# A change to a kernel

A Trainium2 kernel in raw Bass. Each change is traced through the code before it is run; then its result is given, and at the end why.

## The inputs

From the reference program:

~~~python
kernel_name = 'mk_xattn_seq_d2_seqx_r8_78e5ef'
~~~

The reference program's inputs, by name, type and shape:

~~~text
x: float32 [8, 256, 256]
ctx_2048: float32 [8, 1601, 256]
mask_Bx1xSxS2_ff0: float32 [8, 1, 256, 1601]
L0_xattn_Wq: float32 [256, 256]
L0_xattn_bq: float32 [256]
L0_xattn_Wk: float32 [256, 64]
L0_xattn_bk: float32 [64]
L0_xattn_Wv: float32 [256, 64]
L0_xattn_bv: float32 [64]
L0_xattn_Wo: float32 [256, 256]
L0_xattn_bo: float32 [256]
L0_xattn_gamma: float32 [256]
L0_xattn_beta: float32 [256]
L1_xattn_ln1_w: float32 [256]
L1_xattn_ln1_b: float32 [256]
L1_xattn_ln2_w: float32 [256]
L1_xattn_ln2_b: float32 [256]
L1_xattn_maa_x: float32 [256]
L1_xattn_maa_w1: float32 [256, 160]
L1_xattn_maa_w2: float32 [5, 32, 256]
L1_xattn_maa_stack: float32 [1, 5, 256]
L1_xattn_time_decay: float32 [256]
L1_xattn_td_w1: float32 [256, 64]
L1_xattn_td_w2: float32 [64, 256]
L1_xattn_u: float32 [32, 8, 1]
L1_xattn_Wr: float32 [256, 256]
L1_xattn_Wk: float32 [256, 256]
L1_xattn_Wv: float32 [256, 256]
L1_xattn_Wg: float32 [256, 256]
L1_xattn_Wo: float32 [256, 256]
L1_xattn_gn_w: float32 [256]
L1_xattn_gn_b: float32 [256]
L1_xattn_ffn_maa_k: float32 [256]
L1_xattn_ffn_maa_r: float32 [256]
L1_xattn_Wfk: float32 [256, 256]
L1_xattn_Wfr: float32 [256, 256]
L1_xattn_Wfv: float32 [256, 256]
~~~

## The kernel

This version passes the check below. Parts that the changes do not touch are left out, as marked.

~~~python
from contextlib import ExitStack
from math import prod
import concourse.bass as bass
from concourse import mybir
F32, BF16, I32 = mybir.dt.float32, mybir.dt.bfloat16, mybir.dt.int32
ACT, ALU, AX = mybir.ActivationFunctionType, mybir.AluOpType, mybir.AxisListType
P = 128
B, L, S, E = 8, 256, 1601, 256
NH, KV, HD = 32, 8, 8
G = NH // KV
EC, LC = E // P, L // P
NC = -(-S // P)
WIDTH = [min(P, S - P * c) for c in range(NC)]
NK = 4
PIECE = [(0, 401), (401, 400), (801, 400), (1201, 400)]
SCALE = float(HD) ** -0.5
# ... lines 17 to 22 stand in the diff
HEADROOM, LEAST = 45.0, 1e-30
GQ = 2
GROUPS = 2 * GQ
# ... lines 26 to 31 stand in the diff
T = TB * L
TC = T // P
NPAIR = B // TB
CHANNEL_VECTORS = ["bq", "ln1_w", "ln1_b", "ln2_w", "ln2_b", "maa_x", "s0", "s1", "s2", "s3", "s4",
                   "time_decay", "u", "gn_w", "gn_b", "ffn_maa_k", "ffn_maa_r"]
MIX_ORDER = [2, 1, 0, 3, 4]
# ... lines 38 to 44 stand in the diff
A_ROUNDS = [31, 32, 33, 34]
B_ROUNDS = [9, 10, 11, 12]
class Signal:
    def __init__(self, ctx, nc, name, per=1):
        self.sem, self.per = ctx.enter_context(nc.semaphore(name)), per
    def at(self, turn, k=None):
        return turn * self.per + (self.per if k is None else k)
# ... lines 52 to 66 left out
def build(nc, dram, out):
    ctx = ExitStack()
    with ctx:
        def sb(name, shape, dt=F32):
# ... lines 71 to 78 stand in the diff
        heads_up = sb("heads_up", [P, 32])
        heads_turned = sb("heads_turned", [P, 16])
        same = sb("same", [P, HD, 16])
        block = sb("block", [P, HD, 16])
        ones = sb("ones", [P, 1])
        w_kv = sb("w_kv", [P, EC, P])
        b_kv = sb("b_kv", [P, 1])
        w_q = sb("w_q", [P, EC, E])
        w_o = sb("w_o", [P, EC, E])
        chan = sb("chan", [P, len(CHANNEL_VECTORS), EC])
# ... lines 89 to 95 left out
        wsq = {n: sb("w_" + n, [P, EC, E]) for n in SQUARE_WEIGHTS}
# ... lines 97 to 100 left out
        ctx_t = sb("ctx_t", [P, EC, S])
        x_t = sb("x_t", [P, EC, L])
        kv32 = sb("kv32", [P, S])
        k_parts = sb("k_parts", [64, 3, S], BF16)
        k_rest = sb("k_rest", [64, S])
        q32 = sb("q32", [P, EC, L])
        q_parts = sb("q_parts", [P, 3, EC, L], BF16)
# ... lines 108 to 110 left out
        k_stack = [sb(f"k_stack{g}", [P, 2, S], BF16) for g in range(GQ)]
        q_stack = [sb(f"q_stack{g}", [P, 2, G, L], BF16) for g in range(GQ)]
# ... lines 113 to 128 left out
        partial_max = sb("partial_max", [P, 32, NK])
# ... lines 130 to 137 left out
        mix = sb("mix", [P, EC, L])
        h_a = sb("h_a", [P, L])
        h_b = sb("h_b", [32, L])
        tmp = [sb(f"tmp{n}", [P, EC, L]) for n in range(2)]
        xm = [sb(f"xm{n}", [P, EC, L]) for n in range(5)]
        td_h = sb("td_h", [64, L])
        k_c, r_c, g_c = (sb(n, [P, EC, L]) for n in ("k_c", "r_c", "g_c"))
        v_c = sb("v_c", [P, EC, L + 1])
        w_c = sb("w_c", [P, EC, L + 1])
        w_log = sb("w_log", [P, EC, L])
        vs = sb("vs", [P, HD, EC, L + 1])
# ... lines 149 to 157 left out
        raw_v, raw_g = xm[0], xm[1]
        psum = ctx.enter_context(nc.psum_tensor("psum", [P, 8, 512], F32))
        ps = [psum[:, 2 * s:2 * s + 2, :] for s in range(2)]
        po = psum[:, 4, :]
        def bank(n):
# ... lines 163 to 182 stand in the diff
        shift_turned = [sig(f"shift_turned{g}") for g in range(GQ)]
        shift_kept = [sig(f"shift_kept{g}") for g in range(GQ)]
        shift_split = [sig(f"shift_split{g}") for g in range(GQ)]
        shift_out = [sig(f"shift_out{g}", 16) for g in range(GQ)]
        shift_in = [sig(f"shift_in{g}", 32) for g in range(GQ)]
# ... lines 188 to 214 left out
        full_in = sig("full_in", 16 * GQ * NK)
        full_scored, full_reduced = sig("full_scored", GQ * UNITS), sig("full_reduced", GQ * UNITS)
        chunk_in = sig("chunk_in", 16 * STEPS)
# ... lines 218 to 243 stand in the diff
            for j in range(HD):
                p0 = 32 * (j % 4) + 16 * (j // 4)
                yield wsq["Wo"][p0:p0 + 16, :, :], wo_rows[j]
                yield gn[p0:p0 + 16, :, :], gn_rows[j][:, at_gn:at_gn + 2, :]
            yield first_rows[:, :, :, :], c["first_rows"]
            yield s_init[:, :, :, :], c["s_init"]
# ... lines 250 to 253 left out
        def _(sp):
            def load_ctx(a):
                src = dram["ctx_t"][a % B].rearrange("(c p) s -> p c s", p=P)
                for n, (at, w) in enumerate(PIECE):
                    sp.dma_start(ctx_t[:, :, at:at + w], src[:, :, at:at + w]).then_inc(ctx_in[n].sem, 16)
            def load_x_t(a):
                sp.dma_start(x_t[:, :, :], dram["x_t"][a % B].rearrange("(c p) l -> p c l", p=P)).then_inc(xt_in.sem, 16)
            def load_mask(a):
                sp.wait_ge(kv_proj.sem, kv_proj.at(a))
                sp.dma_start(ctx_t[:, :, :], dram["mask"][a % B].rearrange("(c p) s -> p c s", p=P))\
# ... lines 264 to 289 stand in the diff
                  .then_inc(shift_out[g].sem, 16)
            def shift_to_stack(n, g):
                sp.wait_ge(shift_out[g].sem, shift_out[g].at(n))
                src = shift_d[n % B, g].rearrange("t (u z k) l -> z t u (k l)", z=2, k=4)
                for half in range(2):
                    p0 = HALF * half + DOT
                    sp.dma_start(q_stack[g][p0:p0 + 3, :, :, :].rearrange("p t (u h) l -> p (t u) (h l)", u=2), src[half])\
                      .then_inc(shift_in[g].sem, 16)
            def load_x_rows(c):
                if c > 0:
                    sp.wait_ge(x0_ready.sem, x0_ready.at(c - 1))
                sp.dma_start(x_rows[:, :, :], dram["x"][c % B].rearrange("(c p) n -> p c n", p=P)).then_inc(x_in.sem, 16)
            def spread_v(c):
# ... lines 303 to 305 left out
                for j in range(HD):
                    p0 = 32 * (j % 4) + 16 * (j // 4)
                    src = v_c[p0:p0 + 16, :, :].rearrange("p e l -> p (e l)").rearrange("p (a n) -> p a n", a=1)
                    sp.dma_start(vs[:, j, :, :].rearrange("p e l -> p (e l)"), src.broadcast_to([16, HD, EC * (L + 1)]))\
# ... lines 310 to 315 left out
            def full_masks(n, g):
                for m, (at, w) in enumerate(PIECE):
                    before = g * UNITS + m * 32
                    sp.wait_ge(full_reduced.sem, full_reduced.at(n - B, before))
                    sp.dma_start(full_mask[:, :, 0:w],
                                 dram["mask"][n % B].rearrange("(c p) s -> p c s", p=P)[:, :, at:at + w])\
                      .then_inc(full_in.sem, 16)
            def chunk_masks(n, step):
                c = step % NC
                sp.wait_ge(scored.sem, scored.at(n, 2 * step))
                sp.dma_start(chunk_mask[:, :, 0:WIDTH[c]],
                             dram["mask"][n % B].rearrange("(c p) s -> p c s", p=P)[:, :, P * c:P * c + WIDTH[c]])\
                  .then_inc(chunk_in.sem, 16)
            def all_turns(lo, general):
                hi = lo + B
# ... lines 331 to 343 stand in the diff
                    sp.wait_ge(mask_seen.sem, mask_seen.at(lo))
                sp.wait_ge(kv_proj.sem, kv_proj.at(lo))
# ... lines 346 to 348 left out
                for it in range(lo, hi + 2):
                    f, a, b, c, d = elements(it, lo)
                    for step in range(STEPS):
                        if general and b is not None:
                            chunk_masks(b, step)
                        if step == 0:
                            if b is not None:
                                load_stacks(b, 1)
                            if c is not None:
                                load_x_rows(c)
                        if step == 8 and a is not None:
                            if it == lo and not general:
                                load_mask(a)
                            store_q_parts(a)
                            store_k_parts(a)
                        if step == 12 and d is not None and it <= hi:
# ... lines 365 to 379 left out
                        if step == 26 and a is not None:
                            load_stacks(a, 0)
# ... lines 382 to 385 left out
                            shift_to_stack(a, 0)
                        if step == 44 and f is not None and not general:
# ... lines 388 to 396 stand in the diff
            with sp.If(general > 0):
                store_out(B - 1)
# ... lines 399 to 406 left out
        def _(pool):
            n_link = [0]
            def link(ins):
                n_link[0] += 1
                ins.then_inc(pool_chained.sem, 1)
                pool.wait_ge(pool_chained.sem, n_link[0])
            def copy_v(n, g):
                src = v_st[:, :, 32 * g:32 * g + 32]
                nc.gpsimd.tensor_copy(v_aug[g][:, 0:NC - 1, :, 0:HD],
                                      src[:, 0:NC - 1, :].rearrange("p c (j d) -> p c j d", d=HD))\
                  .then_inc(v_copied[g].sem, 1)
                w = WIDTH[-1]
                nc.gpsimd.tensor_copy(v_aug[g][0:w, NC - 1, :, 0:HD],
                                      src[0:w, NC - 1, :].rearrange("p (j d) -> p j d", d=HD))\
                  .then_inc(v_copied[g].sem, 1)
            def split_k(a):
# ... lines 423 to 433 stand in the diff
                pool.wait_ge(q_out.sem, q_out.at(a - 1))
                nc.gpsimd.tensor_copy(q_parts[:, 0, :, :], q32[:, :, :]).then_inc(q_high.sem, 1)
                pool.wait_ge(q_high.sem, q_high.at(a))
                nc.gpsimd.tensor_tensor(q_rest[:, :, :], q32[:, :, :], q_parts[:, 0, :, :], ALU.subtract)\
                  .then_inc(q_r1.sem, 1)
                pool.wait_ge(q_r1.sem, q_r1.at(a))
                nc.gpsimd.tensor_copy(q_parts[:, 1, :, :], q_rest[:, :, :]).then_inc(q_mid.sem, 1)
                pool.wait_ge(q_mid.sem, q_mid.at(a))
                nc.gpsimd.tensor_tensor(q_parts[:, 2, :, :], q_rest[:, :, :], q_parts[:, 1, :, :], ALU.subtract)\
                  .then_inc(q_low.sem, 1)
            def root(c, n):
                pool.wait_ge(var_ready.sem, var_ready.at(c, n + 1))
                col = 0 if n == 0 else 1
                nc.gpsimd.tensor_tensor(rstd[:, :], moments[:, :, 1], eps[:, col:col + 1].broadcast_to([P, LC]), ALU.add)\
# ... lines 448 to 450 left out
            def add_bo(c):
                pool.wait_ge(x_in.sem, x_in.at(c))
                pool.wait_ge(late_in.sem, ALL_LATE)
                nc.gpsimd.tensor_tensor(x_rows[:, :, :], x_rows[:, :, :], rows[:, 0:1, :].broadcast_to([P, LC, E]), ALU.add)\
                  .then_inc(xb_ready.sem, 1)
            def mixed(c, n):
                pool.wait_ge(xxx_used.sem, xxx_used.at(c, n + 1))
                nc.gpsimd.tensor_tensor(xm[MIX_ORDER[n]][:, :, :], tmp[n % 2][:, :, :], xa[:, :, 1:L + 1], ALU.add)\
# ... lines 459 to 473 left out
            def prepare():
                pool.wait_ge(late_in.sem, ALL_LATE)
# ... lines 476 to 488 left out
                last.then_inc(prepared.sem, 1)
            def all_turns(lo):
                hi = lo + B
# ... lines 492 to 524 left out
            nc.gpsimd.memset(eps[:, 1:2], EPS1)
            nc.gpsimd.memset(minus_half[:, :], -0.5)
            nc.gpsimd.memset(ones[:, :], 1.0)
# ... lines 528 to 533 stand in the diff
            all_turns(0)
            pool.wait_ge(flagged.sem, 1)
            general = pool.value_load(flags[0:1, 0:1], min_val=0, max_val=1)
            with pool.If(general > 0):
                pool.wait_ge(out_stored.sem, out_stored.at(B - 1))
                all_turns(B)
# ... lines 540 to 558 stand in the diff
                    act.wait_ge(weighed.sem, turn_step - NP + 1)
                act.wait_ge(scored.sem, scored.at(b, 2 * step + t + 1))
                w = WIDTH[step % NC]
                nc.scalar.activation(probs[turn_step % NP][t][0:w, :, :], ps[t][0:w, :, :], ACT.Exp).then_inc(exped.sem, 1)
            def side(step, c, d):
                if d is not None:
                    if step == 2:
                        act.wait_ge(kk_done.sem, kk_done.at(d))
                        nc.scalar.activation(kk_relu[:, :, :], halves(7), ACT.Relu).then_inc(kk_relued.sem, 1)
                        act.wait_ge(kk_relued.sem, kk_relued.at(d))
                        nc.scalar.activation(kk_c[:, :, :], kk_relu[:, :, :], ACT.Square).then_inc(kk_ready.sem, 1)
                    if step == 0:
                        act.wait_ge(rr_done.sem, rr_done.at(d))
                        nc.scalar.activation(rr_tanh, halves(6), ACT.Tanh, scale=0.5).then_inc(rr_ready.sem, 1)
                if c is None:
                    return
                if step == 14:
                    act.wait_ge(h_done.sem, h_done.at(c))
                    nc.scalar.activation(h_a[:, :], bank(5)[:, 0:L], ACT.Tanh).then_inc(h_ready.sem, 1)
                    nc.scalar.activation(h_b[:, :], bank(5)[0:32, L:2 * L], ACT.Tanh).then_inc(h_ready.sem, 1)
                if step == 18:
                    act.wait_ge(td1_done.sem, td1_done.at(c))
                    nc.scalar.activation(td_h[:, :], bank(7)[0:64, 0:L], ACT.Tanh).then_inc(td1_ready.sem, 1)
                if step == 20:
                    act.wait_ge(td2_done.sem, td2_done.at(c))
                    for e in range(EC):
                        last = nc.scalar.activation(w_log[:, e, :], halves(6)[:, e, :], ACT.Exp, bias=vec("time_decay", e))
                    last.then_inc(w_log_ready.sem, 1)
                    act.wait_ge(w_log_ready.sem, w_log_ready.at(c))
                    act.wait_ge(cleared.sem, 1)
                    nc.scalar.activation(w_c[:, :, 1:L + 1], w_log[:, :, :], ACT.Exp, scale=-1.0).then_inc(w_ready.sem, 1)
                if step == 28:
                    act.wait_ge(g_done.sem, g_done.at(c))
                    nc.scalar.activation(g_tanh[:, :, :], halves(7), ACT.Tanh, scale=0.5).then_inc(gt_ready.sem, 1)
# ... lines 593 to 595 left out
                if step == 40:
                    act.wait_ge(o_var.sem, o_var.at(c))
                    nc.scalar.activation(std_o[:, :, :], halves(5), ACT.Sqrt, bias=eps[:, 1:2]).then_inc(std_ready.sem, 1)
            def all_turns(lo):
                project(lo)
                for it in range(lo, lo + B + 2):
                    f, a, b, c, d = elements(it, lo)
                    for step in range(STEPS):
                        if b is not None:
                            exp_tile(b, step, 0)
# ... lines 606 to 611 stand in the diff
            with act.If(general > 0):
                act.wait_ge(out_stored.sem, out_stored.at(B - 1))
                all_turns(B)
        @block_ctx.tensor
        def _(pe):
            def mm(dst, lhsT, rhs, start=True, stop=True):
                return nc.tensor.matmul(dst, lhsT, rhs, start=start, stop=stop)
            def project_kv(a, n, to):
                at, w = PIECE[n]
                pe.wait_ge(ctx_in[n].sem, ctx_in[n].at(a))
                for e in range(EC):
                    last = mm(bank(to)[:, 0:w], w_kv[:, e, :], ctx_t[:, e, at:at + w], e == 0, e == EC - 1)
                last.then_inc(kv_proj.sem, 1)
            def project_q(a, to):
                pe.wait_ge(xt_in.sem, xt_in.at(a))
                for m in range(EC):
                    for e in range(EC):
                        last = mm(halves(to)[:, m, :], w_q[:, e, P * m:P * m + P], x_t[:, e, :], e == 0, e == EC - 1)
                    last.then_inc(q_proj.sem, 1)
            def turn_v(a, part, to):
                pe.wait_ge(kv_biased.sem, kv_biased.at(a))
                chunks = range(8) if part == 0 else range(8, NC)
                for c in chunks:
                    w = WIDTH[c]
                    last = nc.tensor.transpose(bank(to)[0:w, 64 * (c % 8):64 * (c % 8) + 64], kv32[64:128, P * c:P * c + w],
                                               ident[64:128, 64:128])
                last.then_inc(v_turned.sem, 1)
            def sub_round(n, g, r):
                t, pair = r // 2, r % 2
                pe.wait_ge(stack_in[g].sem, stack_in[g].at(n))
                pe.wait_ge(sub_reduced[g].sem, sub_reduced[g].at(n, r))
                for u in range(4):
                    hd, lc = u // LC, u % LC
                    for half in range(2):
                        p0 = HALF * half
# ... lines 647 to 650 left out
            def full_rounds(n, g):
                base = g * UNITS
                pe.wait_ge(stack_in[g].sem, stack_in[g].at(n))
                for m, (at, w) in enumerate(PIECE):
                    pe.wait_ge(full_in.sem, full_in.at(n - B, 16 * (g * NK + m + 1)))
                    for u in range(32):
                        t, pair, half, hd, lc = u // 16, u // 8 % 2, u // 4 % 2, u // 2 % 2, u % 2
                        p0, dst = HALF * half, bank(6 + u % 2)[:, 0:w]
                        pe.wait_ge(full_reduced.sem, full_reduced.at(n - B, max(base + 32 * m + u - 1, 0)))
                        mm(dst, ident[:, :], full_mask[:, lc, 0:w], True, False)
                        mm(dst, q_stack[g][p0:p0 + DOT, t, 2 * pair + hd, P * lc:P * lc + P],
                           k_stack[g][p0:p0 + DOT, t, at:at + w], False, True).then_inc(full_scored.sem, 1)
            def turn_shift(n, g):
                pe.wait_ge(shift_neg[g].sem, shift_neg[g].at(n))
                mm(bank(6)[0:32, 0:P], neg_shift[:, :], ident[:, :]).then_inc(shift_turned[g].sem, 1)
            def score_tile(b, step, t, general):
# ... lines 667 to 669 left out
                if c == 0 and t == 0 and pair == 0:
                    pe.wait_ge(stack_in[g].sem, stack_in[g].at(b))
                    pe.wait_ge(shift_in[g].sem, shift_in[g].at(b))
                pe.wait_ge(exped.sem, max(tile - 1, 0))
                for half in range(2):
                    p0 = HALF * half
# ... lines 676 to 721 left out
            def gather(c, part):
                for j in range(4 * part, 4 * part + 4):
                    pe.wait_ge(y_ready.sem, y_ready.at(c, j + 1))
                    p0 = 32 * (j % 4)
# ... lines 726 to 771 left out
            def side(step, it, lo, general):
                f, a, b, c, d = elements(it, lo)
                if c is not None:
# ... lines 775 to 777 left out
                    elif step == 2:
                        pe.wait_ge(o_normed.sem, o_normed.at(c, 4))
                        if c == lo and not general:
                            pe.wait_ge(late_in.sem, ALL_LATE)
                            pe.wait_ge(prepared.sem, 1)
# ... lines 783 to 828 left out
                    elif step == 34:
                        if f is not None:
                            pe.wait_ge(kv_biased.sem, kv_biased.at(f, 2))
# ... lines 832 to 837 left out
                    elif step == 38:
                        pe.wait_ge(d_squared.sem, d_squared.at(c))
                        mm(bank(5), block[:, :, :], d_sq[:, :, :]).then_inc(o_var.sem, 1)
                    elif step == 44:
                        pe.wait_ge(og_ready.sem, og_ready.at(c))
                        if f is not None:
                            pe.wait_ge(kv_biased.sem, kv_biased.at(f, 3))
# ... lines 845 to 868 left out
                if b is not None:
# ... lines 870 to 883 left out
                    elif step == 42:
                        if c is not None:
                            pe.wait_ge(std_ready.sem, std_ready.at(c))
                        elif f is not None:
                            pe.wait_ge(kv_biased.sem, kv_biased.at(f, 2))
                        turn_output(b, 2, 5)
                if a is not None:
                    if it == lo and step in (2, 4):
                        for n in (step - 2, step - 1):
# ... lines 893 to 896 left out
                            else:
                                pe.wait_ge(kv_biased.sem, kv_biased.at(a, n - 1))
# ... lines 899 to 903 left out
                if c is not None:
# ... lines 905 to 911 left out
                    elif step == 28:
                        pe.wait_ge(rk_ready.sem, rk_ready.at(c))
                        mm(bank(6), same[:, :, :], rk[:, :, :]).then_inc(rk_summed.sem, 1)
                    elif step == 36:
# ... lines 916 to 920 left out
                        mm(bank(7), block[:, :, :], o_c[:, :, :]).then_inc(o_mean.sem, 1)
                if f is not None:
                    for n in range(NK):
# ... lines 924 to 927 left out
                        elif n == 1:
                            pe.wait_ge(kv_biased.sem, kv_biased.at(f, 1))
# ... lines 930 to 936 left out
                    if step == 46:
                        pe.wait_ge(kv_biased.sem, kv_biased.at(f))
# ... lines 939 to 948 stand in the diff
                pe.wait_ge(q_scaled.sem, q_scaled.at(a))
                pe.wait_ge(v_kept.sem, v_kept.at(a))
# ... lines 951 to 956 left out
            def all_turns(lo, general):
                first_projection(lo, general)
                for it in range(lo, lo + B + 2):
                    f, a, b, c, d = elements(it, lo)
                    for step in range(0, STEPS, 2):
# ... lines 962 to 984 left out
                            weigh(b, step - 1)
                        if it == B and step == 8 and not general:
# ... lines 987 to 996 stand in the diff
            with pe.If(general > 0):
                pe.wait_ge(out_stored.sem, out_stored.at(B - 1))
                all_turns(B, True)
        @block_ctx.vector
        def _(dve):
            n_link = [0]
            def link(ins):
                n_link[0] += 1
                ins.then_inc(chained.sem, 1)
                dve.wait_ge(chained.sem, n_link[0])
            def scale_q(a, at):
                dve.wait_ge(q_proj.sem, q_proj.at(a))
                if a > 0:
                    dve.wait_ge(q_low.sem, q_low.at(a - 1))
                for m in range(EC):
                    last = nc.vector.tensor_scalar(q32[:, m, :], halves(at)[:, m, :], vec("bq", m), SCALE, ALU.add, ALU.mult)
                last.then_inc(q_scaled.sem, 1)
            def bias_kv(f, n, at_bank):
                at, w = PIECE[n]
                dve.wait_ge(kv_proj.sem, kv_proj.at(f, n + 1))
                if n == 0:
                    dve.wait_ge(v_turned.sem, v_turned.at(f - 1))
                    dve.wait_ge(k_low.sem, k_low.at(f - 1))
                nc.vector.tensor_scalar(kv32[:, at:at + w], bank(at_bank)[:, 0:w], b_kv[:, 0:1], None, ALU.add)\
                  .then_inc(kv_biased.sem, 1)
# ... lines 1022 to 1032 left out
            def see_mask(a, lc):
                dve.wait_ge(mask_in.sem, mask_in.at(a))
                nc.vector.tensor_reduce(mask_max[:, a, lc:lc + 1], ctx_t[:, lc, :], AX.X, ALU.max,
                                        apply_absolute_value=True).then_inc(mask_seen.sem, 1)
# ... lines 1037 to 1041 left out
            def reduce_full(n, g):
# ... lines 1043 to 1049 left out
                nc.vector.tensor_reduce(row_max[:, :], partial_max[:, :, :], AX.X, ALU.max).then_inc(sub_reduced[g].sem, 4)
# ... lines 1051 to 1077 left out
            def keep_output(b, group):
                dve.wait_ge(weighed.sem, weighed.at(b, NC * (group + 1)))
                dve.wait_ge(o_turned.sem, o_turned.at(b, group))
                nc.vector.tensor_copy(o_raw[:, :], po).then_inc(o_kept.sem, 1)
# ... lines 1082 to 1136 left out
            def state_pass(c, j):
# ... lines 1138 to 1144 left out
                flat = vs[:, j, :, :].rearrange("p e l -> p (e l)")
                nc.vector.tensor_tensor_scan(flat, w_c[:, :, :].rearrange("p e l -> p (e l)"), flat, 0.0, ALU.mult, ALU.add)\
                  .then_inc(s_ready.sem, 1)
            def count_over():
                low = xn[:, :, :].rearrange("p c n -> p (c n)")
                link(nc.vector.tensor_scalar(low, r_den[:, :, :, :].rearrange("p b g n -> p (b g n)"), LEAST, None, ALU.is_lt))
                nc.vector.tensor_reduce(over[:, 0:1], low, AX.X, ALU.max)
                link(nc.vector.tensor_reduce(over[:, 1:2], mask_max[:, :, :], AX.XY, ALU.max))
# ... lines 1153 to 1161 left out
            def write_out(d):
                dve.wait_ge(rr_ready.sem, rr_ready.at(d))
                dve.wait_ge(ff_done.sem, ff_done.at(d))
                nc.vector.scalar_tensor_tensor(ff, rr_tanh, 1.0, halves(6), ALU.add, ALU.mult).then_inc(ff_used.sem, 1)
                dve.wait_ge(ff_used.sem, ff_used.at(d))
                if d > 0:
                    dve.wait_ge(out_stored.sem, out_stored.at(d - 1))
# ... lines 1169 to 1193 stand in the diff
                        for n in range(NK):
                            bias_kv(a, n, KV_SECOND[n])
# ... lines 1196 to 1198 left out
                        if not general:
                            see_mask(a, 0)
                            see_mask(a, 1)
                    if c is not None:
# ... lines 1203 to 1205 left out
                        nc.vector.tensor_copy(attn_t[:, :, :], halves(5)).then_inc(attn_kept.sem, 1)
                    if it > lo and a is not None:
                        keep_v(a, 0, 6)
                        if not general:
                            see_mask(a, 0)
                    if c is not None:
                        dve.wait_ge(xb_ready.sem, xb_ready.at(c))
                        dve.wait_ge(wo_done.sem, wo_done.at(c))
                        nc.vector.tensor_tensor(x0[:, :, :], halves(5), x_rows[:, :, :], ALU.add).then_inc(x0_ready.sem, 1)
                        dve.wait_ge(x0_ready.sem, x0_ready.at(c))
                        row_moments(x0, c, 0)
                        link(scaled_rows(x0, x0, c, 0))
                        link(nc.vector.tensor_tensor(x0[:, :, :], x0[:, :, :], rows[:, 1:2, :].broadcast_to([P, LC, E]), ALU.mult))
# ... lines 1219 to 1248 left out
                    if c is not None:
# ... lines 1250 to 1255 left out
                        nc.vector.tensor_copy(v_c[:, :, 1:L + 1], halves(6)).then_inc(v_ready.sem, 1)
# ... lines 1257 to 1259 left out
                        nc.vector.tensor_copy(k_c[:, :, :], halves(5)).then_inc(k_ready.sem, 1)
# ... lines 1261 to 1266 left out
                    if c is not None:
# ... lines 1268 to 1270 left out
                        nc.vector.tensor_copy(r_c[:, :, :], halves(6)).then_inc(r_ready.sem, 1)
# ... lines 1272 to 1307 left out
                    if c is not None:
                        dve.wait_ge(gathered.sem, gathered.at(c))
                        dve.wait_ge(bonus_ready.sem, bonus_ready.at(c))
                        nc.vector.tensor_tensor(o_c[:, :, :], halves(5), bonus[:, :, :], ALU.add).then_inc(o_ready.sem, 1)
                    if a is not None:
                        split_shift(a, 0)
                    if c is not None:
                        dve.wait_ge(o_ready.sem, o_ready.at(c))
                        dve.wait_ge(o_mean.sem, o_mean.at(c))
                        nc.vector.tensor_tensor(d_c[:, :, :], o_c[:, :, :], halves(7), ALU.subtract).then_inc(d_ready.sem, 1)
# ... lines 1318 to 1322 left out
                    if c is not None:
                        dve.wait_ge(d_ready.sem, d_ready.at(c))
                        dve.wait_ge(std_ready.sem, std_ready.at(c))
                        link(nc.vector.reciprocal(std_o[:, :, :], std_o[:, :, :]))
                        link(nc.vector.tensor_tensor(o_c[:, :, :], d_c[:, :, :], std_o[:, :, :], ALU.mult))
# ... lines 1328 to 1330 left out
                        link(last)
# ... lines 1332 to 1335 left out
                    if c is not None:
                        dve.wait_ge(x1_done.sem, x1_done.at(c))
                        nc.vector.tensor_tensor(x1[:, :, :], halves(6), x0[:, :, :], ALU.add).then_inc(x1_ready.sem, 1)
# ... lines 1339 to 1342 left out
                    if c is not None:
                        scaled_rows(xn, x1, c, 2).then_inc(xn2_ready.sem, 1)
                        dve.wait_ge(xt2_turned.sem, xt2_turned.at(c))
# ... lines 1346 to 1359 stand in the diff
            general = dve.value_load(flags[0:1, 0:1], min_val=0, max_val=1)
            with dve.If(general > 0):
                dve.wait_ge(out_stored.sem, out_stored.at(B - 1))
                all_turns(B, True)
def kernel(**inputs):
# ... lines 1365 to 1402 left out
    dram = {n: nc.dram_tensor("in_" + n, v.shape, _mybir.dt.from_np(v.dtype), kind="ExternalInput").ap()
# ... lines 1404 to 1408 left out
~~~

## The check

Each version is built for the chip and then run in the instruction-level simulator with its race detector on. The run must end, and the outputs must be finite and agree with the reference within bounds. A version can fail by a data race, a semaphore race, a deadlock, NaN or inf, wrong values, a read of memory that it has not written, or a refusal by the build. The simulator fills memory that was never written with NaN and refuses most reads of bytes that still belong to an earlier tile. The race detector takes semaphore waits and drains, with what follows from them, as order. Queue order serves between TensorE's matmuls and transposes, except in the row-tile case below; on another engine it does not order a compute instruction's write after an earlier compute instruction's read, whatever the distance. It also counts as data races, when nothing orders them, two engines on one PSUM bank and 32-partition quadrant, reads included; two matmuls from different row tiles of one tiling mode into one bank and quadrant; and two Pool instructions in which different Q7 cores both read or both write the same 16 partitions, the cores being counted from each operand's start partition. A wait on an engine's compute instruction covers its earlier compute instructions. Most reads of SBUF or PSUM bytes last written under another tensor's name are refused, padding included.

## Change 1, to the kernel above

~~~diff
--- before.py
+++ after.py
@@ -17,6 +17,7 @@
 EPS0, EPS1 = 1e-6, 1e-5
 Q_PARTS = (0, 1, 2, 0, 1, 0)
 K_PARTS = (0, 0, 0, 1, 1, 2)
+RUNS = [(0, 3), (3, 2), (5, 1)]
 NR = len(Q_PARTS)
 DOT = NR * HD
 HALF = 64
@@ -26,6 +27,7 @@
 STEPS = GROUPS * NC
 TILES = 2 * STEPS
 HALF_STEPS = STEPS // GQ
+SPLIT = [(0, 801), (801, 800)]
 NP = 3
 UNITS = 32 * NK
 TB = 2
@@ -38,7 +40,7 @@
 SQUARE_WEIGHTS = ["Wr", "Wk", "Wv", "Wg", "Wo", "Wfk", "Wfr", "Wfv"]
 DIVIDED = (NC + 1, 3 * NC + 1)
 LIGHT = (2, 8, 10, 18, 38, 42, 48)
-KV_FIRST = (7, 5, 7, 5)
+KV_FIRST = (0, 1, 2, 3)
 KV_SECOND = (5, 6, 5, 6)
 KV_BANK = (5, 5, 6, 7)
 KV_STEP = [30, 32, 40, 40]
@@ -71,8 +73,8 @@
             return ctx.enter_context(nc.sbuf_tensor(name, shape, dt))
         def sig(name, per=1):
             return Signal(ctx, nc, name, per)
-        k_st_d = nc.dram_tensor("k_stacked", [B, KV, NR, HD, S], BF16).ap()
-        q_st_d = nc.dram_tensor("q_stacked", [B, NH, NR, HD, L], BF16).ap()
+        k_st_d = nc.dram_tensor("k_stacked", [B, NR, KV, HD, S], BF16).ap()
+        q_st_d = nc.dram_tensor("q_stacked", [B, NH, 3, HD, L], BF16).ap()
         shift_d = nc.dram_tensor("shift_stacked", [B, GQ, 3, 32, P], BF16).ap()
         ident = sb("ident", [P, P])
         heads = sb("heads", [P, 32])
@@ -163,20 +165,22 @@
             return psum[:, n, :]
         def halves(n):
             return psum[:, n, :].rearrange("p (c l) -> p c l", c=2)
-        early_in, late_in = sig("early_in", 16 * 5), sig("late_in")
-        cleared, prepared, acc_cleared, v_ones = sig("cleared"), sig("prepared"), sig("acc_cleared"), sig("v_ones")
+        early_in, early_q, late_in = sig("early_in", 16 * 2), sig("early_q", 16 * 3), sig("late_in")
+        cleared, cleared_up = sig("cleared"), sig("cleared_up")
+        prepared, acc_cleared, v_ones, warmed = sig("prepared"), sig("acc_cleared"), sig("v_ones"), sig("warmed")
         chained, pool_chained = sig("chained"), sig("pool_chained")
         ctx_in = [sig(f"ctx_in{n}", 16) for n in range(NK)]
         xt_in, x_in, mask_in = sig("xt_in", 16), sig("x_in", 16), sig("mask_in", 16)
         kv_proj, kv_biased = sig("kv_proj", NK), sig("kv_biased", NK)
         q_proj, q_scaled = sig("q_proj", EC), sig("q_scaled")
         k_high, k_r1, k_mid, k_low = sig("k_high"), sig("k_r1"), sig("k_mid"), sig("k_low")
+        first_high, first_r1, first_mid = sig("first_high", 2), sig("first_r1", 2), sig("first_mid", 2)
         q_high, q_r1, q_mid, q_low = sig("q_high"), sig("q_r1"), sig("q_mid"), sig("q_low")
-        k_out, q_out = sig("k_out", 16 * NR), sig("q_out", 16 * NR * EC)
+        k_out, q_out = sig("k_out", 16 * len(RUNS)), sig("q_out", 16 * 3 * EC)
         v_turned, v_kept = sig("v_turned", 2), sig("v_kept", 2)
         v_copied = [sig(f"v_copied{g}", 2) for g in range(GQ)]
         mask_seen = sig("mask_seen", LC)
-        stack_in = [sig(f"stack_in{g}", 64) for g in range(GQ)]
+        stack_in = [sig(f"stack_in{g}", 16 * 2 * (2 + len(RUNS))) for g in range(GQ)]
         sub_scored = [sig(f"sub_scored{g}", 4) for g in range(GQ)]
         sub_reduced = [sig(f"sub_reduced{g}", 4) for g in range(GQ)]
         shift_neg = [sig(f"shift_neg{g}") for g in range(GQ)]
@@ -218,26 +222,42 @@
         def vec(name, c):
             n = CHANNEL_VECTORS.index(name)
             return chan[:, n, c:c + 1]
+        def split_turn(a):
+            return a - 1 - a // B
+        def load_stack_half(eng, n, g, half):
+            k0, p0 = 4 * g + 2 * half, HALF * half
+            for t in range(2):
+                eng.dma_start(k_stack[g][p0:p0 + DOT, t, :], k_st_d[n % B, :, k0 + t])\
+                  .then_inc(stack_in[g].sem, 16)
+            for r0, m in RUNS:
+                lo, hi = p0 + HD * r0, p0 + HD * (r0 + m)
+                eng.dma_start(q_stack[g][lo:hi, :, :, :].rearrange("p t h l -> p (t h) l"),
+                              q_st_d[n % B][4 * k0:4 * k0 + 8, 0:m].rearrange("h r d l -> (r d) h l"))\
+                  .then_inc(stack_in[g].sem, 16)
+        def store_queries(eng, a):
+            for m in range(3):
+                for c in range(EC):
+                    eng.dma_start(q_st_d[a % B][16 * c:16 * c + 16, m], q_parts[:, m, c, :]).then_inc(q_out.sem, 16)
         def elements(it, lo):
             return [n if lo <= n < lo + B else None for n in (it + 2, it + 1, it, it - 1, it - 2)]
         def late_loads():
             c = dram
-            yield heads[:, :], c["heads"]
-            for m in range(HD):
-                yield heads_turned[16 * m:16 * m + 16, :], c["ident"][0:16, 0:16]
             yield w_o[:, :, :], c["L0_xattn_Wo"].rearrange("(c p) n -> p c n", p=P)
             for n, name in enumerate(["L0_xattn_bo", "L0_xattn_gamma", "L0_xattn_beta"]):
                 yield rows[:, n, :], c[name].rearrange("(a n) -> a n", a=1).broadcast_to([P, E])
             yield w1[:, :, :], c["L1_xattn_maa_w1"].rearrange("(c p) n -> p c n", p=P)
+            for n in ["Wr", "Wk", "Wfk", "Wfr", "Wfv"]:
+                yield wsq[n][:, :, :], c[n + "_t"].rearrange("(c p) n -> p c n", p=P)
+            yield raw_v[:, :, :], c["Wv_t"].rearrange("(c p) n -> p c n", p=P)
+            yield raw_g[:, :, :], c["Wg_t"].rearrange("(c p) n -> p c n", p=P)
+            yield heads[:, :], c["heads"]
+            for m in range(HD):
+                yield heads_turned[16 * m:16 * m + 16, :], c["ident"][0:16, 0:16]
             for f in range(4):
                 yield w2[32 * f:32 * f + 32, :], c["L1_xattn_maa_w2"][f]
             yield w2_last[:, :], c["L1_xattn_maa_w2"][4]
             yield td1[:, :, :], c["L1_xattn_td_w1"].rearrange("(c p) n -> p c n", p=P)
             yield td2[:, :], c["L1_xattn_td_w2"]
-            for n in ["Wr", "Wk", "Wfk", "Wfr", "Wfv"]:
-                yield wsq[n][:, :, :], c[n + "_t"].rearrange("(c p) n -> p c n", p=P)
-            yield raw_v[:, :, :], c["Wv_t"].rearrange("(c p) n -> p c n", p=P)
-            yield raw_g[:, :, :], c["Wg_t"].rearrange("(c p) n -> p c n", p=P)
             wo_rows = c["Wo_t"].rearrange("(c h j) n -> j h c n", c=EC, j=HD)
             gn_rows = c["chan"].rearrange("(h j) n c -> j h n c", j=HD)
             at_gn = CHANNEL_VECTORS.index("gn_w")
@@ -264,26 +284,21 @@
                   .then_inc(mask_in.sem, 16)
             def store_k_parts(a):
                 sp.wait_ge(k_low.sem, k_low.at(a))
-                for r, n in enumerate(K_PARTS):
-                    sp.dma_start(k_st_d[a % B][:, r], k_parts[:, n, :]).then_inc(k_out.sem, 16)
+                for r0, m in RUNS:
+                    src = k_parts[:, K_PARTS[r0], :].rearrange("p (a s) -> p a s", a=1)
+                    sp.dma_start(k_st_d[a % B, r0:r0 + m].rearrange("r k d s -> (k d) r s"), src.broadcast_to([64, m, S]))\
+                      .then_inc(k_out.sem, 16)
             def store_q_parts(a):
                 sp.wait_ge(q_low.sem, q_low.at(a))
-                for r, n in enumerate(Q_PARTS):
-                    for c in range(EC):
-                        sp.dma_start(q_st_d[a % B][16 * c:16 * c + 16, r], q_parts[:, n, c, :]).then_inc(q_out.sem, 16)
-            def load_stacks(n, g):
+                store_queries(sp, a)
+            def load_stacks(n, g, halves=(0, 1)):
                 if n > 0:
                     sp.wait_ge(scored.sem, scored.at(n - 1, TILES // GQ * (g + 1)))
                     sp.wait_ge(sub_reduced[g].sem, sub_reduced[g].at(n - 1))
                 sp.wait_ge(k_out.sem, k_out.at(n))
                 sp.wait_ge(q_out.sem, q_out.at(n))
-                for half in range(2):
-                    k0, p0 = 4 * g + 2 * half, HALF * half
-                    sp.dma_start(k_stack[g][p0:p0 + DOT, :, :],
-                                 k_st_d[n % B][k0:k0 + 2].rearrange("k r d s -> (r d) k s")).then_inc(stack_in[g].sem, 16)
-                    sp.dma_start(q_stack[g][p0:p0 + DOT, :, :, :].rearrange("p t h l -> p (t h) l"),
-                                 q_st_d[n % B][4 * k0:4 * k0 + 8].rearrange("h r d l -> (r d) h l"))\
-                      .then_inc(stack_in[g].sem, 16)
+                for half in halves:
+                    load_stack_half(sp, n, g, half)
             def shift_to_dram(n, g):
                 sp.wait_ge(shift_split[g].sem, shift_split[g].at(n))
                 sp.dma_start(shift_d[n % B, g].rearrange("t m l -> m t l"), shift_parts[:, :, :])\
@@ -331,13 +346,18 @@
                 load_ctx(lo)
                 load_x_t(lo)
                 if not general:
-                    load_mask(lo)
+                    sp.dma_start(w_q[:, :, :], dram["L0_xattn_Wq"].rearrange("(c p) n -> p c n", p=P))\
+                      .then_inc(early_q.sem, 16)
+                    sp.dma_start(chan[:, :, :], dram["chan"]).then_inc(early_q.sem, 16)
+                    sp.dma_start(ident[:, :], dram["ident"]).then_inc(early_q.sem, 16)
                     sp.wait_ge(cleared.sem, 1)
+                    sp.wait_ge(cleared_up.sem, 1)
                 store_k_parts(lo)
-                store_q_parts(lo)
-                load_stacks(lo, 0)
+                load_stacks(lo, 0, (0,))
                 if general:
                     full_masks(lo, 0)
+                else:
+                    load_mask(lo)
                 shift_to_dram(lo, 0)
                 shift_to_stack(lo, 0)
                 if not general:
@@ -388,9 +408,6 @@
                             load_mask(f)
             sp.dma_start(w_kv[:, :, :], dram["w_kv"].rearrange("(c p) n -> p c n", p=P)).then_inc(early_in.sem, 16)
             sp.dma_start(b_kv[:, :], dram["b_kv"]).then_inc(early_in.sem, 16)
-            sp.dma_start(w_q[:, :, :], dram["L0_xattn_Wq"].rearrange("(c p) n -> p c n", p=P)).then_inc(early_in.sem, 16)
-            sp.dma_start(chan[:, :, :], dram["chan"]).then_inc(early_in.sem, 16)
-            sp.dma_start(ident[:, :], dram["ident"]).then_inc(early_in.sem, 16)
             all_turns(0, False)
             sp.wait_ge(flagged.sem, 1)
             general = sp.value_load(flags[0:1, 0:1], min_val=0, max_val=1)
@@ -423,11 +440,11 @@
                 pool.wait_ge(kv_biased.sem, kv_biased.at(a))
                 pool.wait_ge(k_out.sem, k_out.at(a - 1))
                 nc.gpsimd.tensor_copy(k_parts[:, 0, :], kv32[0:64, :]).then_inc(k_high.sem, 1)
-                pool.wait_ge(k_high.sem, k_high.at(a))
+                pool.wait_ge(k_high.sem, k_high.at(split_turn(a)))
                 nc.gpsimd.tensor_tensor(k_rest[:, :], kv32[0:64, :], k_parts[:, 0, :], ALU.subtract).then_inc(k_r1.sem, 1)
-                pool.wait_ge(k_r1.sem, k_r1.at(a))
+                pool.wait_ge(k_r1.sem, k_r1.at(split_turn(a)))
                 nc.gpsimd.tensor_copy(k_parts[:, 1, :], k_rest[:, :]).then_inc(k_mid.sem, 1)
-                pool.wait_ge(k_mid.sem, k_mid.at(a))
+                pool.wait_ge(k_mid.sem, k_mid.at(split_turn(a)))
                 nc.gpsimd.tensor_tensor(k_parts[:, 2, :], k_rest[:, :], k_parts[:, 1, :], ALU.subtract).then_inc(k_low.sem, 1)
             def split_q(a):
                 pool.wait_ge(q_scaled.sem, q_scaled.at(a))
@@ -528,6 +545,11 @@
             for g in range(GQ):
                 last = nc.gpsimd.memset(v_aug[g][:, :, :, HD:HD + 1], 1.0)
             last.then_inc(v_ones.sem, 1)
+            pool.wait_ge(v_ones.sem, 1)
+            link(nc.gpsimd.memset(k_stack[1][32:64, :, :], 1.0))
+            link(nc.gpsimd.memset(q_stack[1][32:64, :, :, :], 0.0))
+            link(nc.gpsimd.memset(k_stack[1][96:128, :, :], 1.0))
+            nc.gpsimd.memset(q_stack[1][96:128, :, :, :], 0.0).then_inc(cleared_up.sem, 1)
             pool.wait_ge(ctx_in[NK - 1].sem, ctx_in[NK - 1].at(0))
             for dst, src in late:
                 pool.dma_start(dst, src).then_inc(late_in.sem, 16)
@@ -540,19 +562,39 @@
         @block_ctx.scalar
         def _(act):
             def project(a):
+                turn = a // B
                 act.wait_ge(early_in.sem, early_in.at(0))
-                for n, (at, w) in enumerate(PIECE):
+                def biased(n):
+                    at, w = PIECE[n]
                     act.wait_ge(kv_proj.sem, kv_proj.at(a, n + 1))
                     nc.scalar.activation(kv32[:, at:at + w], bank(KV_FIRST[n])[:, 0:w], ACT.Identity, bias=b_kv[:, 0:1])\
                       .then_inc(kv_biased.sem, 1)
-                act.wait_ge(kv_biased.sem, kv_biased.at(a))
-                nc.scalar.activation(k_parts[:, 0, :], kv32[0:64, :], ACT.Copy).then_inc(k_high.sem, 1)
+                def high(h):
+                    at, w = SPLIT[h]
+                    act.wait_ge(kv_biased.sem, kv_biased.at(a, 2 * h + 2))
+                    nc.scalar.activation(k_parts[:, 0, at:at + w], kv32[0:64, at:at + w], ACT.Copy).then_inc(first_high.sem, 1)
+                def mid(h):
+                    at, w = SPLIT[h]
+                    act.wait_ge(first_r1.sem, first_r1.at(turn, h + 1))
+                    nc.scalar.activation(k_parts[:, 1, at:at + w], k_rest[:, at:at + w], ACT.Copy).then_inc(first_mid.sem, 1)
+                biased(0)
+                biased(1)
+                high(0)
+                biased(2)
+                mid(0)
+                biased(3)
+                high(1)
+                mid(1)
                 act.wait_ge(q_scaled.sem, q_scaled.at(a))
                 nc.scalar.activation(q_parts[:, 0, :, :], q32[:, :, :], ACT.Copy).then_inc(q_high.sem, 1)
-                act.wait_ge(k_r1.sem, k_r1.at(a))
-                nc.scalar.activation(k_parts[:, 1, :], k_rest[:, :], ACT.Copy).then_inc(k_mid.sem, 1)
                 act.wait_ge(q_r1.sem, q_r1.at(a))
                 nc.scalar.activation(q_parts[:, 1, :, :], q_rest[:, :, :], ACT.Copy).then_inc(q_mid.sem, 1)
+                act.wait_ge(q_low.sem, q_low.at(a))
+                store_queries(act, a)
+                act.wait_ge(cleared.sem, 1)
+                act.wait_ge(k_out.sem, k_out.at(a))
+                act.wait_ge(q_out.sem, q_out.at(a))
+                load_stack_half(act, a, 0, 1)
             def exp_tile(b, step, t):
                 turn_step = b * STEPS + step
                 if t == 0 and turn_step >= NP:
@@ -606,6 +648,7 @@
                             exp_tile(b, step, 1)
                         side(step, c, d)
             act.wait_ge(v_ones.sem, 1)
+            nc.scalar.activation(partial_max[:, 0, 0:1], ones[:, :], ACT.Exp).then_inc(warmed.sem, 1)
             all_turns(0)
             act.wait_ge(flagged.sem, 1)
             general = act.value_load(flags[0:1, 0:1], min_val=0, max_val=1)
@@ -939,10 +982,13 @@
                         project_q(f, 7)
             def first_projection(a, general):
                 for n in range(NK):
-                    if n >= 2:
-                        pe.wait_ge(kv_biased.sem, kv_biased.at(a, n - 1))
                     project_kv(a, n, KV_FIRST[n])
+                pe.wait_ge(early_q.sem, early_q.at(0))
                 project_q(a, 6)
+                if a == 0:
+                    pe.wait_ge(cleared.sem, 1)
+                    zeros = vs[:, 0:2, :, :].rearrange("p j e l -> p (j e l)")
+                    mm(po, zeros[:, 0:P], zeros[:, P:P + 512]).then_inc(acc_cleared.sem, 1)
                 pe.wait_ge(kv_biased.sem, kv_biased.at(a))
                 turn_v(a, 0, 5)
                 turn_v(a, 1, 7)
@@ -987,10 +1033,7 @@
                             pe.wait_ge(over_counted.sem, 1)
                             mm(psum[0:1, 4, 0:1], over[:, 2:3], ones[:, :]).then_inc(over_summed.sem, 1)
             pe.wait_ge(early_in.sem, early_in.at(0))
-            pe.wait_ge(cleared.sem, 1)
             pe.wait_ge(v_ones.sem, 1)
-            zeros = vs[:, 0:2, :, :].rearrange("p j e l -> p (j e l)")
-            mm(po, zeros[:, 0:P], zeros[:, P:P + 512]).then_inc(acc_cleared.sem, 1)
             all_turns(0, False)
             pe.wait_ge(flagged.sem, 1)
             general = pe.value_load(flags[0:1, 0:1], min_val=0, max_val=1)
@@ -1169,25 +1212,35 @@
                 nc.vector.scalar_tensor_tensor(y_out[:, :, :], ff, 0.5, x1[:, :, :], ALU.mult, ALU.add)\
                   .then_inc(out_ready.sem, 1)
             def all_turns(lo, general):
+                def rest(h):
+                    at, w = SPLIT[h]
+                    dve.wait_ge(first_high.sem, first_high.at(lo // B, h + 1))
+                    nc.vector.tensor_tensor(k_rest[:, at:at + w], kv32[0:64, at:at + w], k_parts[:, 0, at:at + w],
+                                            ALU.subtract).then_inc(first_r1.sem, 1)
+                def low(h):
+                    at, w = SPLIT[h]
+                    dve.wait_ge(first_mid.sem, first_mid.at(lo // B, h + 1))
+                    return nc.vector.tensor_tensor(k_parts[:, 2, at:at + w], k_rest[:, at:at + w], k_parts[:, 1, at:at + w],
+                                                   ALU.subtract)
+                rest(0)
+                low(0)
+                rest(1)
                 scale_q(lo, 6)
-                dve.wait_ge(k_high.sem, k_high.at(lo))
-                nc.vector.tensor_tensor(k_rest[:, :], kv32[0:64, :], k_parts[:, 0, :], ALU.subtract).then_inc(k_r1.sem, 1)
+                low(1).then_inc(k_low.sem, 1)
                 dve.wait_ge(q_high.sem, q_high.at(lo))
                 nc.vector.tensor_tensor(q_rest[:, :, :], q32[:, :, :], q_parts[:, 0, :, :], ALU.subtract).then_inc(q_r1.sem, 1)
-                dve.wait_ge(k_mid.sem, k_mid.at(lo))
-                nc.vector.tensor_tensor(k_parts[:, 2, :], k_rest[:, :], k_parts[:, 1, :], ALU.subtract).then_inc(k_low.sem, 1)
                 dve.wait_ge(q_mid.sem, q_mid.at(lo))
                 nc.vector.tensor_tensor(q_parts[:, 2, :, :], q_rest[:, :, :], q_parts[:, 1, :, :], ALU.subtract)\
                   .then_inc(q_low.sem, 1)
                 keep_v(lo, 0, 5)
                 keep_v(lo, 1, 7)
-                if not general:
-                    see_mask(lo, 0)
-                    see_mask(lo, 1)
                 for r in range(4):
                     reduce_step(lo, 0, r, general)
                 negate_shift(lo, 0)
                 split_shift(lo, 0)
+                if not general:
+                    see_mask(lo, 0)
+                    see_mask(lo, 1)
                 for it in range(lo, lo + B + 2):
                     f, a, b, c, d = elements(it, lo)
                     if it == lo and a is not None:
@@ -1346,14 +1399,13 @@
                         token_differences(c, 0, 7, "ln2_w", "ln2_b")
                         shift_mix(xr2, "ffn_maa_r", xr2_ready)
                         shift_mix(xk2, "ffn_maa_k", xk2_ready)
-            for g in range(GQ):
-                for p0 in (32, 96):
-                    nc.vector.memset(k_stack[g][p0:p0 + 32, :, :], 1.0)
-                    nc.vector.memset(q_stack[g][p0:p0 + 32, :, :, :], 0.0)
+            for p0 in (32, 96):
+                nc.vector.memset(k_stack[0][p0:p0 + 32, :, :], 1.0)
+                nc.vector.memset(q_stack[0][p0:p0 + 32, :, :, :], 0.0)
             nc.vector.memset(w_c[:, :, 0:1], 0.0)
             nc.vector.memset(v_c[:, :, 0:1], 0.0)
             nc.vector.memset(vs[:, 0:2, :, :], 0.0).then_inc(cleared.sem, 1)
-            dve.wait_ge(early_in.sem, early_in.at(0))
+            dve.wait_ge(early_q.sem, early_q.at(0))
             all_turns(0, False)
             dve.wait_ge(flagged.sem, 1)
             nc.vector.memset(idle[:, :], 0.0)
~~~

### Trace

1. The hunks in order.
- `RUNS`, `SPLIT` added; `KV_FIRST` becomes banks 0 to 3.
- `k_st_d` becomes [B, NR, KV, HD, S]; `q_st_d` keeps 3 parts.
- New signals `early_q`, `cleared_up`, `warmed`, `first_high/r1/mid`; `early_in` 32, `k_out` 48, `q_out` 96, `stack_in` 160.
- New `split_turn`, `load_stack_half`, `store_queries`; `late_loads` reordered.
- SP: broadcast K stores; prologue loads `w_q`, `chan`, `ident` on `early_q`, waits `cleared_up`, loads only half 0, moves `load_mask`.
- Pool: `split_k` waits use `split_turn`; four memsets of `k_stack[1]`, `q_stack[1]`.
- ACT: `project` splits K in two column ranges, stores queries, loads half 1; an Exp into `partial_max`.
- PE: wait removed in `first_projection`, `early_q` wait added, zero matmul into `po` moved.
- DVE: `rest`/`low`; `see_mask` moved; memsets of group 0 only; waits `early_q`.

2. Do the totals match? `early_in`: two DMAs, 32. `early_q`: three, 48. `k_out`: three runs, 48. `q_out`: 3 × 2 DMAs, 96. `stack_in`: per half 2 + 3 DMAs, two halves, 160 = 16·2·5. For element `lo`, group 0, SP gives 80 and ACT 80; `sub_round` waits for the full 160. `late_loads` yields the same entries. All agree.

3. Is the stacked layout the same? K: run (0,3) takes `K_PARTS[0]`=0, (3,2) takes `K_PARTS[3]`=1, (5,1) takes `K_PARTS[5]`=2, giving 0,0,0,1,1,2. Q: runs read parts 0:3, 0:2, 0:1, giving 0,1,2,0,1,0 = `Q_PARTS`, at partitions p0+0..23, 24..39, 40..47. `(k d)` merges with strides 8S and S; `(r d)` in `q_st_d` with 8L and L. `k_st_d[n % B, :, k0 + t]` is [6, 8, S] against 48 partitions, r-major as before; the passing `q_st_d[...][16 * c:16 * c + 16, r]` store had that three-against-two form with [16, 8, L]. The broadcast is on the source, which the Trainium skill, "DMA: Bandwidth & Descriptors", permits; each destination element is named once. The layout holds.

4. Does `split_turn` count right? `k_high` is now raised only by Pool. a=1: turn 0, wait 1. a=7: turn 6, wait 7. a=9: 9−1−1=7, wait 8, the eighth Pool split, as 8 is done by ACT and DVE. `k_low` still gets one increment for every element, from `low(1)` for `lo` and from Pool's `split_k` for the others. Counts are consistent.

5. Is the K split chain ordered? `high(0)` waits `kv_biased` 2 (columns 0..800), `rest(0)` waits `first_high` 1, `mid(0)` waits `first_r1` 1, `low(0)` waits `first_mid` 1. `high(1)` waits 4, then `rest(1)`, `mid(1)`, `low(1)` likewise with 2. The ranges 0..800 and 801..1600 are disjoint. `k_low` on `low(1)` covers `low(0)` and, through the waits, all ACT writes. A cycle? `scale_q` needs `q_proj`, which needs only `early_q` and `xt_in`; `mid(1)` needs `rest(1)`, issued before `scale_q`. No cycle.

6. PSUM banks 0 to 3. Each piece has its own bank, so the removed wait guarded a reuse that is gone. `pe.wait_ge(kv_biased.sem, kv_biased.at(a))` follows, so all ACT reads end before `turn_v` and before score tiles write `ps`. `project_q` writes bank 6 and the zero matmul bank 4, apart from ACT's banks. The zero matmul waits `cleared`. No bank is shared.

7. `early_q` readers. PE waits before `project_q` (`w_q`, later `ident`); DVE waits before `all_turns`; ACT follows `q_scaled`. Pool's `prepare` follows `late_in`; its body is left out.

8. ACT's DMAs. `store_queries(act, a)` follows `q_low`, which follows both ACT copies. Half 1 (partitions 64..111) overlaps the DVE memset of 96..127; `act.wait_ge(cleared.sem, 1)` orders it. `k_out` and `q_out` are awaited in full. SP waits `q_out.at(0)`=96, raised by ACT, which needs `k_out` issued earlier by SP. The later `store_q_parts(1)` follows `q_low` of Pool's split, which waits `q_out.at(0)`. This closes.

9. The warm-up Exp. It reads `ones` after `v_ones`, which is on a later Pool instruction than the `ones` memset. It writes `partial_max[:, 0, 0]`. Later DVE writes follow `first_high`, raised by a later ACT instruction, which covers the Exp. `warmed` has no printed waiter, and its increment meets nothing.

10. `load_mask(lo)` now follows `load_stacks(lo, 0, (0,))` and still waits `kv_proj.at(0)`. `see_mask` waits `mask_in` after `split_shift`; SP issues the mask before `shift_to_dram`, so DVE's wait can be met. `sp.wait_ge(mask_seen.sem, mask_seen.at(lo))` comes after `shift_to_stack`. `mask_in` increments: the next mask load at step 8 comes behind that wait. Ordered.

11. The Pool memsets. Are two Pool instructions writing the same 16 partitions from different cores unordered? With cores counted from the start partition, a memset on 32:64 uses cores 0,1 for partitions 32..63, while a 128-partition instruction uses cores 2,3 there. Earlier Pool memsets start at 0; `pool.wait_ge(v_ones.sem, 1)` orders them all first. The first three new memsets are each followed by `link`'s wait. The fourth, `q_stack[1][96:128]`, increments `cleared_up`, and Pool itself does not wait on it. It writes partitions 96..127 by cores 0,1. The next Pool steps are a wait on `ctx_in[3]` and the `late` DMAs, which are not core writes of those partitions by a compute operand. The next compute instructions are in Pool's `all_turns`, whose body is left out.

12. Which printed waits order those later Pool instructions after the fourth memset? `copy_v` writes `v_aug[g]` on partitions 0..127, cores 6,7 for 96..127; its waits are left out. SP waits `cleared_up` before `store_k_parts(0)` and `load_stacks`, so anything behind `k_out.at(0)` or `stack_in` follows the memset: `split_k(1)` waits `k_out.at(0)`, `split_q(1)` waits `q_out.at(0)` only. ACT's query stores do not follow `cleared_up`. `v_kept` follows `v_turned` and DVE's `q_low`, none behind SP's wait. `prepare` follows `late_in`, raised by DMAs that Pool issues after the memset without waiting for it; the Trainium skill, "GPSIMD Engine Reference", says completion does not hold back the next Pool instruction. So a first `copy_v(0, 0)`, `prepare` or `split_q(1)` ahead of any `k_out` wait has no printed order against the memset, and the rule names partitions, not bytes. The leading `v_ones` wait shows the rule applies across tensors; the last memset alone lacks a Pool wait. Whether the first Pool compute sits behind `k_out` is decided in lines left out.

13. SP's loads into `k_stack[1]` follow `cleared_up`, which covers all four memsets. Start partitions 32 and 96 with 32 partitions are legal SBUF operands. `pool_chained` keeps one counter, so links stay consistent.

14. Weighing. Counts, layouts, banks and chains close on printed lines. The one open place is the fourth Pool memset against the next full-width Pool write; the printed lines neither show an unordered pair in sequence nor show the closing wait, the nearest being `pool.wait_ge(k_out.sem, k_out.at(a - 1))` behind SP's `sp.wait_ge(cleared_up.sem, 1)`. The output of element 0 needs `v_aug[0]` early, and no printed wait of `copy_v`, `prepare` or `split_q` follows `cleared_up`, so a data race is slightly likelier than a pass.

Verdict before the run: it fails with a data race (chance of passing: 42 in 100).

### Result

The version failed with a data race.

~~~text
RaceCondition: Serialization hazard (Pool instruction with Q7 core 0 writing SBUF partitions 96-111 then Pool instruction with Q7 core 6 writing SBUF partitions 96-111): the earlier instruction is Pool instruction #15 and engine Pool is only synchronized with Pool instructions through #14 when the current instruction issues; two Q7 cores both reading, or both writing, the same 16 SBUF partitions at the same time can corrupt data and hang the Pool engine (seen on trn2 hardware). Make the Pool engine wait for the earlier instruction's completion before it issues the current one.
Earlier instruction:
I-2163 :  PL Memset wait:S[pool_chained]>=3 out=[dt.bfloat16@q_stack1_set+196608:[[2048, 32], [1, 2048]]] mode=Const constant=0  update:S[cleared_up]++1
Current instruction:
I-2212 :  PL TensorCopy wait:S[v_kept]>=2 out=[dt.float32@v_aug0_set:[[468, 128], [9, 48], [1, 8]]] in=[dt.float32@v_st_set:[[832, 128], [64, 12], [1, 32]]]  update:S[v_copied0]++1
~~~

## Trying a fix

Steps 11 and 12 found it: Pool instruction #15, I-2163, is the fourth memset, with core 0 on partitions 96-111; I-2212, `copy_v`'s write of `v_aug0`, uses core 6 there. Pool is synchronized only through #14. Pool itself must wait on `cleared_up`.

~~~diff
--- before.py
+++ after.py
@@ -551,4 +551,5 @@
             link(nc.gpsimd.memset(k_stack[1][96:128, :, :], 1.0))
             nc.gpsimd.memset(q_stack[1][96:128, :, :, :], 0.0).then_inc(cleared_up.sem, 1)
+            pool.wait_ge(cleared_up.sem, 1)
             pool.wait_ge(ctx_in[NK - 1].sem, ctx_in[NK - 1].at(0))
             for dst, src in late:
~~~

The new wait stands before every later Pool compute instruction, so the fourth memset is complete before `copy_v`, `prepare` or a split can issue. The first three memsets keep their links. `cleared_up` rises once and needs nothing after the wait, so no count changes and no cycle forms. The remaining risk is a second fault behind the first, perhaps in the new ACT loads or the split K chain, whose printed waits close. Chance of passing: 86 in 100.

The patched version passed the check.

The run confirms that the one added wait is enough for the check; the patched version was not run on a chip. The patch cures the fault: Pool now waits for its own memset, and all four memsets stay on Pool. It gives up only the freedom of Pool to go on to the `ctx_in` wait and the `late` DMAs before the last memset has finished. Other places for the wait, such as directly before `all_turns(0)`, were not run.

## Why change 1 failed

The rule that decides is the check's: two Pool instructions in which different Q7 cores write the same 16 partitions need a wait or an explicit drain by Pool, whichever tensors they write. In the passing kernel these memsets ran on VectorE, where that rule does not apply.

The message reports corruption and hangs seen on trn2 for such pairs. The Trainium skill, "GPSIMD Engine Reference", agrees that consecutive Pool instructions are no barrier between cores. An actual overlap on a chip: not run.

The trace in hindsight. Steps 11 and 12 decided it and hold on the fourth memset and on `v_kept`. Steps 12 and 14 are false on one point. `split_q(1)` waits `q_scaled.at(1)`, which DVE raises only in its loop, after `see_mask(lo, 0)` has waited `mask_in`. SP issues that mask load behind its wait on `cleared_up`, so printed waits do order `split_q(1)` after the fourth memset. Two reasons are also inexact, though their conclusions stand. In step 5, `project_q` needs more than `early_q` and `xt_in`: it also stands behind PE's waits on `early_in`, `v_ones` and `ctx_in`. In step 8, the stores by which ACT raises `q_out` come before ACT's wait on `k_out` and do not need it; only the load of half 1 does.

The counts hold on recount: 32, 48, 48, 96, 160; `split_turn(9)` = 7, wait 8. Steps 11, 12 and 14 rested on Pool's left-out `all_turns` and the unprinted waits of `copy_v`, and step 7 on the unprinted `prepare`. The message settles the doubt of step 12: the first `copy_v` of group 0 issues with no order after the memset. `prepare` is not in the message and its place is not printed; the wait in the patched version covers it in any case.

To carry over. When instructions are moved to Pool, count the cores of each operand from its start partition. Where different cores of two Pool instructions both write, or both read, the same 16 partitions, whatever the tensor, check that between them Pool has an explicit drain or waits on the earlier one's semaphore or on a signal that is ordered after it. A wait by another engine orders later Pool instructions only if Pool then waits on something that follows that wait.
